# A change to a kernel

A Trainium2 kernel in Tile for eight cores. Each change is traced through the code before it is run; then its result is given, and at the end why.

## The inputs

From the reference program:

~~~python
kernel_name = 'mk_adaln_d1_jaxref_r8_74aec2'
_drawn_inputs = setup_float32
def setup_float32(seed: int=0):
    np.random.seed(seed)
    _w = jnp.asarray
    def _L0_attn_setup():
        import jax, jax.numpy as jnp
        import numpy as np
        B, T, E, H = (4, 256, 128, 16)
        S = E // H
        key = jax.random.key(0)
        ks = jax.random.split(key, 4)
        x = jax.random.normal(ks[0], (B, T, E), dtype=jnp.float32)
        Wk = jax.random.normal(ks[1], (E, E), dtype=jnp.float32) * E ** (-0.5)
        Wq = jax.random.normal(ks[2], (E, E), dtype=jnp.float32) * E ** (-0.5)
        Wo = jax.random.normal(ks[3], (E, E), dtype=jnp.float32) * E ** (-0.5)
        bo = jnp.zeros((E,), dtype=jnp.float32)
        return {'x': x, 'Wk': Wk, 'Wq': Wq, 'Wo': Wo, 'bo': bo}
    _L0_attn_in = _L0_attn_setup()
    def _L0_ffn_setup():
        import jax, jax.numpy as jnp
        import numpy as np
        TOP_K = 2
        key = jax.random.key(0)
        ks = jax.random.split(key, 6)
        B, T, H, E, F = (2, 256, 128, 8, 512)
        s = 0.02
        return {'hidden_states': jax.random.normal(ks[0], (B, T, H), dtype=jnp.float32), 'router_w': jax.random.normal(ks[1], (E, H), dtype=jnp.float32) * s, 'w1': jax.random.normal(ks[2], (E, F, H), dtype=jnp.float32) * s, 'b1': jax.random.normal(ks[3], (E, F), dtype=jnp.float32) * s, 'w2': jax.random.normal(ks[4], (E, H, F), dtype=jnp.float32) * s, 'b2': jax.random.normal(ks[5], (E, H), dtype=jnp.float32) * s}
    _L0_ffn_in = _L0_ffn_setup()
    _L0_c = _w((lambda *s: np.random.randn(*s).astype(np.float32) * 0.05)(4, 128))
    _L0_wmod = _w((lambda *s: np.random.randn(*s).astype(np.float32) * 0.05)(128, 6 * 128) * 128 ** (-0.5))
    _d = {'L0_attn_x': _L0_attn_in['x'], 'L0_attn_Wk': _L0_attn_in['Wk'], 'L0_attn_Wq': _L0_attn_in['Wq'], 'L0_attn_Wo': _L0_attn_in['Wo'], 'L0_attn_bo': _L0_attn_in['bo'], 'L0_ffn_router_w': _L0_ffn_in['router_w'], 'L0_ffn_w1': _L0_ffn_in['w1'], 'L0_ffn_b1': _L0_ffn_in['b1'], 'L0_ffn_w2': _L0_ffn_in['w2'], 'L0_ffn_b2': _L0_ffn_in['b2'], 'L0_c': _L0_c, 'L0_wmod': _L0_wmod}
    _x0 = _d['L0_attn_x']
    _d['L0_attn_x'] = jax.random.normal(jax.random.fold_in(jax.random.key(0), 1), (4, 512, 128), dtype=_x0.dtype)
    del _x0
    return _d
def setup_float32(seed=0):
    import zlib
    import numpy as np
    out = dict(_drawn_inputs(seed))
    spreads = {'L0_attn_bo': (0.0, 0.323)}
    factors = {'L0_attn_Wk': 4.654,
     'L0_ffn_router_w': 6.347,
     'L0_ffn_w1': 6.049,
     'L0_ffn_b1': 8.0,
     'L0_ffn_w2': 5.951,
     'L0_ffn_b2': 8.0}
    for name, (base, spread) in spreads.items():
        noise = np.random.default_rng([zlib.crc32(name.encode()), seed]).standard_normal(out[name].shape)
        drawn = base * np.exp(spread * noise) if base else spread * noise
        out[name] = jnp.asarray(drawn.astype(out[name].dtype))
    for name, factor in factors.items():
        out[name] = (out[name] * factor).astype(out[name].dtype)
    return out
def setup_inputs():
    return {k: jnp.asarray(v).astype(jnp.bfloat16) for k, v in setup_float32(0).items()}
~~~

## The kernel

This version passes the check below.

~~~python
import ml_dtypes
import numpy as np
from concourse import mybir
import concourse.bass as bass
A = mybir.ActivationFunctionType
O = mybir.AluOpType
BF = mybir.dt.bfloat16
F32 = mybir.dt.float32
SCALE = 128.0 ** -0.5
EPS = 1e-5
SAFE = 70.0
FOLDS = (2, 3, 4, 6, 7, 9, 11, 12)
I32 = mybir.dt.int32
def input_shard_spec():
    return {
        "L0_attn_x": (("core_a", "core_b"), None, None),
        "L0_c": (("core_a", "core_b"), None),
    }
def _constants():
    k = np.zeros((128, 276), np.float32)
    k[:, 0:128] = np.eye(128)
    k[:, 128:256] = np.eye(128)
    k[0, 128:256] = -1.0
    p = np.arange(128)
    for j in range(4):
        k[:, 256 + j] = (p // 8) % 4 == j
    for h in range(16):
        k[:, 260 + h] = p // 8 == h
    return k.astype(ml_dtypes.bfloat16)
def kernel(tc, ins, outs):
    nc = tc.nc
    out = outs[0]
    with (
        tc.sbuf_pool(name="const", bufs=1) as cp,
        tc.sbuf_pool(name="work", bufs=2) as wp,
        tc.psum_pool(name="big", bufs=2) as bigp,
        tc.psum_pool(name="accp", bufs=2) as accp,
        tc.psum_pool(name="misc", bufs=2) as mp,
    ):
        c_col = cp.tile([128, 1], BF, name="c_col")
        nc.scalar.dma_start(out=c_col[:], in_=ins["L0_c"][:, :].rearrange("o d -> d o"))
        x_sb = cp.tile([128, 4, 128], BF, name="x_sb")
        nc.sync.dma_start(
            out=x_sb[:].rearrange("p (h j) d -> p h j d", h=2),
            in_=ins["L0_attn_x"][0].rearrange("(h p j) d -> p h j d", h=2, j=2),
        )
        wmod = cp.tile([128, 768], BF, name="wmod")
        nc.scalar.dma_start(out=wmod[:], in_=ins["L0_wmod"][:, :])
        kf = cp.tile([128, 276], BF, name="kf")
        ktab = nc.inline_tensor(_constants(), name="ktab")
        nc.sync.dma_start(out=kf[:], in_=ktab[:])
        wk = cp.tile([128, 128], BF, name="wk")
        nc.sync.dma_start(out=wk[:], in_=ins["L0_attn_Wk"][:, :])
        wq = cp.tile([128, 128], BF, name="wq")
        nc.sync.dma_start(out=wq[:], in_=ins["L0_attn_Wq"][:, :])
        w1t = cp.tile([128, 4096], BF, name="w1t")
        nc.sync.dma_start_transpose(w1t[:], ins["L0_ffn_w1"].rearrange("e f h -> (e f) h"))
        w2t = cp.tile([128, 4, 1024], BF, name="w2t")
        nc.sync.dma_start_transpose(w2t[:], ins["L0_ffn_w2"].rearrange("e h f -> (e h) f"))
        wo = cp.tile([128, 128], BF, name="wo")
        nc.sync.dma_start(out=wo[:], in_=ins["L0_attn_Wo"][:, :])
        bo = cp.tile([1, 128], BF, name="bo")
        nc.sync.dma_start(out=bo[:], in_=ins["L0_attn_bo"][:].rearrange("(o d) -> o d", o=1))
        rwT = cp.tile([128, 8], BF, name="rwT")
        nc.sync.dma_start(out=rwT[:], in_=ins["L0_ffn_router_w"][:, :].rearrange("e d -> d e"))
        b2 = cp.tile([8, 128], BF, name="b2")
        nc.sync.dma_start(out=b2[:], in_=ins["L0_ffn_b2"][:, :])
        btile = cp.tile([128, 4096], BF, name="btile")
        nc.gpsimd.memset(btile[:, 0:2048].bitcast(F32), 0.0)
        c_neg = cp.tile([128, 1], F32, name="cn")
        cn_ins = nc.gpsimd.tensor_scalar(c_neg[:], c_col[:], -1.0, 80.0, O.mult, O.min)
        with tc.issue_after(cn_ins.ins):
            nc.gpsimd.memset(btile[:, 2048:4096].bitcast(F32), 0.0)
        b1row = ins["L0_ffn_b1"][:, :].rearrange("(o e) f -> o (e f)", o=1)
        nc.scalar.dma_start(out=btile[0:1, 0:2048], in_=b1row[:, 0:2048])
        nc.gpsimd.dma_start(out=btile[0:1, 2048:4096], in_=b1row[:, 2048:4096])
        pid = nc.tensor.partition_id()
        pid_ins = nc.cur_bb.bb.instructions[-1]
        hb = pid % 2
        zw = cp.tile([128, 512], BF, name="zw")
        nc.vector.memset(zw[:], 0.0)
        with tc.issue_after(pid_ins):
            warm = bigp.tile([128, 512], F32, name="warm", tag="big")
            for _ in range(8):
                wm = nc.tensor.matmul(warm[:], zw[:, 0:128], zw[:], start=True, stop=True)
        nc.scalar.preload_act_table_set("natural_log_exp_and_others")
        kz = [cp.tile([128, 4, 256], BF, name=f"kz{u}") for u in range(2)]
        for u in range(2):
            nc.vector.memset(kz[u][:], 0.0)
        ones = cp.tile([128, 128], BF, name="ones")
        nc.vector.memset(ones[:], 1.0)
        bog = cp.tile([128, 128], BF, name="bog")
        nc.gpsimd.memset(bog[:], 0.0)
        b2g = cp.tile([128, 128], BF, name="b2g")
        nc.gpsimd.memset(b2g[:], 0.0)
        gtb = [cp.tile([128, 128], BF, name=f"gtb{X}") for X in range(2)]
        for X in range(2):
            nc.gpsimd.memset(gtb[X][:], 0.0)
        epst = cp.tile([128, 1], F32, name="epst")
        nc.vector.memset(epst[:], EPS)
        mhalf = cp.tile([128, 1], F32, name="mhalf")
        nc.vector.memset(mhalf[:], -0.5)
        ebase = cp.tile([128, 1], F32, name="ebase")
        nc.vector.memset(ebase[:], float(np.e))
        zs = cp.tile([128, 1], F32, name="zs")
        nc.vector.memset(zs[:], 1.0)
        nc.vector.memset(zs[0:1, :], 0.0)
        zb = cp.tile([128, 1], F32, name="zb")
        nc.vector.memset(zb[:], 0.0)
        nc.vector.memset(zb[0:1, :], 1.0)
        vaug = cp.tile([128, 4, 16, 9], BF, name="vaug")
        nc.gpsimd.memset(vaug[:, :, :, 8:9], 1.0)
        ident = kf[:, 0:128]
        mask4 = kf[:, 256:260]
        ec = cp.tile([128, 1], F32, name="ec")
        ec_ins = nc.scalar.activation(ec[:], c_neg[:], A.Exp)
        nc.vector.tensor_scalar_add(ec[:], ec[:], 1.0)
        scf = cp.tile([128, 1], F32, name="scf")
        sc = cp.tile([128, 1], BF, name="sc")
        nc.vector.reciprocal(ec[:], ec[:])
        sc_ins = nc.vector.tensor_tensor(sc[:], c_col[:], ec[:], O.mult)
        nc.gpsimd.tensor_tensor(scf[:], c_col[:], ec[:], O.mult)
        scr = cp.tile([128, 1], F32, name="scr")
        nc.gpsimd.tensor_tensor(scr[:], scf[:], sc[:], O.subtract)
        sc2 = cp.tile([128, 1], BF, name="sc2")
        nc.gpsimd.tensor_copy(sc2[:], scr[:])
        scr2 = cp.tile([128, 1], F32, name="scr2")
        nc.gpsimd.tensor_tensor(scr2[:], scr[:], sc2[:], O.subtract)
        scb = cp.tile([128, 3, 128], BF, name="scb")
        nc.gpsimd.tensor_copy(scb[:, 0], sc[:].to_broadcast([128, 128]))
        nc.gpsimd.tensor_copy(scb[:, 1], sc2[:].to_broadcast([128, 128]))
        nc.gpsimd.tensor_copy(scb[:, 2], scr2[:].to_broadcast([128, 128]))
        modc = cp.tile([128, 4], F32, name="modc")
        with tc.issue_after(wm.ins):
            ps_mod = mp.tile([128, 4], F32, name="ps_mod", tag="misc")
            for i, s in enumerate((0, 3, 1, 4)):
                nc.tensor.matmul(ps_mod[:, i:i + 1], wmod[:, 128 * s:128 * s + 128], sc[:], start=True, stop=True)
        nc.scalar.activation(modc[:, 0:2], ps_mod[:, 0:2], A.Copy)
        nc.scalar.activation(modc[:, 2:4], ps_mod[:, 2:4], A.Copy, bias=1.0)
        sa, sb, ca1, cb1 = (modc[:, i:i + 1] for i in range(4))
        st = cp.tile([128, 4, 6], F32, name="st")
        mv = cp.tile([128, 4, 2], F32, name="mv")
        for t in range(4):
            nc.vector.bn_stats(st[:, t, :], x_sb[:, t, :])
        for t in range(4):
            nc.vector.bn_aggr(mv[:, t, :], st[:, t, :])
        rs = cp.tile([128, 4], F32, name="rs")
        with tc.issue_after(ec_ins.ins):
            nc.scalar.activation(rs[:], mv[:, :, 1], A.Ln, bias=epst[:])
        nc.scalar.activation(rs[:], rs[:], A.Exp, scale=-0.5)
        nmr = cp.tile([128, 4], F32, name="nmr")
        xn = cp.tile([128, 4, 128], BF, name="xn")
        hT = cp.tile([128, 512], BF, name="hT")
        with tc.issue_after(sc_ins.ins):
            nc.vector.scalar_tensor_tensor(nmr[:], mv[:, :, 0], -1.0, rs[:], O.mult, O.mult)
            for t in range(3):
                nc.vector.tensor_scalar(xn[:, t, :], x_sb[:, t, :], mv[:, t, 0:1], rs[:, t:t + 1], O.subtract, O.mult)
        nc.scalar.activation(xn[:, 3, :], x_sb[:, 3, :], A.Identity, bias=nmr[:, 3:4], scale=rs[:, 3:4])
        for u in range(2):
            ps_t = bigp.tile([128, 256], BF, name="ps_t", tag="big")
            for v in range(2):
                tr = nc.tensor.transpose(ps_t[:, 128 * v:128 * v + 128], xn[:, 2 * u + v, :], ident)
            if u == 1:
                nc.scalar.activation(hT[:, 256:512], ps_t[:], A.Identity, bias=sa, scale=ca1)
            else:
                nc.vector.tensor_scalar(hT[:, 0:256], ps_t[:], ca1, sa, O.mult, O.add)
        ps_k = [mp.tile([128, 256], F32, name=f"ps_k{u}", tag="misc") for u in range(2)]
        ps_v = accp.tile([128, 512], F32, name="ps_v", tag="acc")
        ps_qg = accp.tile([128, 512], F32, name="ps_qg", tag="acc")
        ps_q, ps_g = ps_qg[:, 0:256], ps_qg[:, 256:512]
        with tc.issue_after(tr.ins):
            for _ in range(3):
                nc.tensor.matmul(ps_v[:, 0:256], zw[:, 0:128], zw[:, 0:256], start=True, stop=True, skip_group_check=True)
            nc.tensor.matmul(ps_k[0][:], wk[:], hT[:, 0:256], start=True, stop=True)
        nc.tensor.matmul(ps_q, wq[:], hT[:, bass.ds(hb * 256, 256)], start=True, stop=True, skip_group_check=True)
        nc.tensor.matmul(ps_k[1][:], wk[:], hT[:, 256:512], start=True, stop=True)
        kT = cp.tile([128, 512], BF, name="kT")
        qbd = cp.tile([128, 2, 4, 128], BF, name="qbd")
        def qmask(X):
            return nc.vector.tensor_tensor(
                qbd[:, X], ps_q[:, 128 * X:128 * X + 128].unsqueeze(1).to_broadcast([128, 4, 128]),
                mask4.unsqueeze(2).to_broadcast([128, 4, 128]), O.mult)
        for g in range(2):
            nc.scalar.copy(kz[0][32 * g:32 * g + 32, g, :], ps_k[0][32 * g:32 * g + 32, :])
        nc.scalar.copy(kT[64:128, 0:256], ps_k[0][64:128, :])
        q0 = qmask(0)
        for i, w in enumerate((wmod[:, 256:384], wmod[:, 640:768])):
            for k in range(3):
                nc.tensor.matmul(ps_g[:, 128 * i:128 * i + 128], scb[:, k], w, start=(k == 0), stop=(k == 2),
                                 skip_group_check=True)
        for t in range(4):
            nc.tensor.matmul(ps_v[:, 128 * t:128 * t + 128], hT[:, 128 * t:128 * t + 128], wk[:], start=True, stop=True,
                             skip_group_check=True)
        with tc.issue_after(q0.ins):
            nc.vector.tensor_copy(kT[:, 256:512], ps_k[1][:])
            for g in range(2):
                nc.vector.tensor_copy(kz[1][32 * g:32 * g + 32, g, :], kT[32 * g:32 * g + 32, 256:512])
            va = nc.vector.tensor_copy(vaug[:, :, :, 0:8], ps_v[:].rearrange("p (t h s) -> p t h s", t=4, h=16))
        for u in range(2):
            for g in range(2, 4):
                nc.gpsimd.tensor_copy(kz[u][32 * g:32 * g + 32, g, :], kT[32 * g:32 * g + 32, 256 * u:256 * u + 256])
        with tc.issue_after(va.ins):
            qabs = cp.tile([128, 1], F32, name="qabs")
            nc.vector.tensor_reduce(qabs[:], ps_q, mybir.AxisListType.X, O.max, apply_absolute_value=True)
            qmask(1)
        ksq = cp.tile([128, 64, 8], BF, name="ksq")
        nc.vector.tensor_tensor(ksq[:], vaug[:, :, :, 0:8].rearrange("p t h s -> p (t h) s"),
                                vaug[:, :, :, 0:8].rearrange("p t h s -> p (t h) s"), O.mult)
        kn = cp.tile([128, 64], F32, name="kn")
        nc.vector.tensor_reduce(kn[:], ksq[:], mybir.AxisListType.X, O.add)
        kq = cp.tile([128, 2], F32, name="kq")
        nc.vector.tensor_reduce(kq[:, 0:1], kn[:], mybir.AxisListType.X, O.max)
        nc.vector.tensor_tensor(kq[:, 1:2], qabs[:], qabs[:], O.mult)
        kqb = cp.tile([128, 2, 128], BF, name="kqb")
        kqb_ins = nc.vector.tensor_copy(kqb[:], kq[:].unsqueeze(2).to_broadcast([128, 2, 128]))
        fin = {}
        lm = cp.tile([128, 128], BF, name="lm")
        nc.gpsimd.tensor_scalar(lm[:], kf[:, 128:256], cb1, None, O.mult)
        nc.gpsimd.tensor_copy(lm[:, 0:1], sb)
        tc.mark_branch_hint_location("guard", hint="LikelyTaken", engines=[mybir.EngineType.Pool])
        gab = cp.tile([128, 2, 128], F32, name="gab")
        gs = cp.tile([128, 2, 128], F32, name="gs")
        wog = cp.tile([128, 128], BF, name="wog")
        gbb = cp.tile([128, 128], BF, name="gbb")
        w2g = cp.tile([128, 4, 8, 128], BF, name="w2g")
        every = [cp.tile([128, 8, 128], BF, name=f"every{X}") for X in range(2)]
        def fold_w2(e):
            for hf in range(2):
                last = nc.gpsimd.tensor_tensor(w2g[:, 2 * hf:2 * hf + 2, e], w2t[:, 2 * hf:2 * hf + 2, 128 * e:128 * e + 128],
                                        gbb[:].unsqueeze(1).to_broadcast([128, 2, 128]), O.mult)
            return last
        w1f = cp.tile([128, 4096], BF, name="w1f")
        rwf = cp.tile([128, 8], BF, name="rwf")
        def fold_router():
            pw = mp.tile([128, 8], F32, name="pwr", tag="misc")
            nc.tensor.matmul(pw[:], lm[:], rwT[:], start=True, stop=True)
            nc.vector.tensor_copy(rwf[:], pw[:])
        def fold_w1(e):
            pw = mp.tile([128, 512], F32, name="pw", tag="misc")
            nc.tensor.matmul(pw[:], lm[:], w1t[:, 512 * e:512 * e + 512], start=True, stop=True)
            nc.vector.tensor_tensor(w1f[:, 512 * e:512 * e + 512], pw[:], btile[:, 512 * e:512 * e + 512], O.add)
        def modulate():
            pg = ps_g[:, 0:256].rearrange("p (a d) -> p a d", a=2)
            nc.vector.tensor_scalar(gs[:], pg, 0.0, 2.0, O.is_ge, O.mult)
            nc.vector.tensor_scalar_add(gs[:], gs[:], -1.0)
            nc.vector.tensor_tensor(gab[:], pg, gs[:], O.mult)
            nc.vector.scalar_tensor_tensor(gab[:], gab[:], 0.25, gs[:], O.max, O.mult)
            nc.gpsimd.tensor_tensor(wog[:], wo[:], gab[:, 0, :], O.mult)
            nc.gpsimd.tensor_tensor(bog[0:1, :], bo[:], gab[0:1, 0, :], O.mult)
            nc.gpsimd.tensor_copy(gbb[:], gab[:, 1, :])
            nc.gpsimd.tensor_tensor(b2g[0:8, :], b2[:], gab[0:8, 1, :], O.mult)
            for e in (4, 5):
                fin["w2"] = fold_w2(e)
        guard = cp.tile([128, 128], I32, name="guard")
        safe = cp.tile([128, 2, 16, 8], BF, name="safe")
        nc.gpsimd.memset(safe[:], 0.0)
        kd = tc.dram_tile([128, 512], BF, name="kd")
        qd = tc.dram_tile([2, 128, 128], BF, name="qd")
        def bound(after):
            pf = mp.tile([128, 144], F32, name="pf", tag="misc")
            with tc.issue_after(after.ins):
                nc.tensor.matmul(pf[:, 0:128], kqb[:, 0], ident, start=True, stop=True, skip_group_check=True)
            nc.tensor.matmul(pf[:, 128:144], kqb[:, 1], kf[:, 260:276], start=True, stop=True, skip_group_check=True)
            kq2 = cp.tile([128, 2], F32, name="kq2")
            nc.vector.tensor_reduce(kq2[:, 0:1], pf[:, 0:128], mybir.AxisListType.X, O.max)
            nc.vector.tensor_reduce(kq2[:, 1:2], pf[:, 128:144], mybir.AxisListType.X, O.max)
            nc.vector.tensor_scalar(guard[:], kq2[:, 0:1].to_broadcast([128, 128]), kq2[:, 1:2], (SAFE / SCALE) ** 2,
                                    O.mult, O.is_gt)
        def fallback():
            with tc.issue_after(fin["w2"].ins):
                flag = nc.values_load(guard[0:1, 0:1], engines=[mybir.EngineType.Pool], min_val=0, max_val=1)
            fin["flag"] = nc.cur_bb.bb.instructions[-1]
            with tc.If(flag != 0, preferred_fallthrough_block=True, label="guard"):
                gp = nc.gpsimd
                for g in range(4):
                    for u in range(2):
                        gp.dma_start(out=kd[32 * g:32 * g + 32, 256 * u:256 * u + 256], in_=kz[u][32 * g:32 * g + 32, g, :])
                for X in range(2):
                    for h in range(16):
                        gp.dma_start(out=qd[X, 8 * h:8 * h + 8, :], in_=qbd[8 * h:8 * h + 8, X, h % 4, :])
                qt = cp.tile([128, 2, 128], BF, name="qt")
                for X in range(2):
                    for r in range(8):
                        gp.dma_start(out=qt[:, X, 16 * r:16 * r + 16],
                                     in_=qd[X, 16 * r:16 * r + 16, :].rearrange("e q -> q e"))
                kb = cp.tile([128, 2, 8, 512], BF, name="kb")
                pr = cp.tile([128, 2, 9, 512], F32, name="prod")
                sm = cp.tile([128, 2, 512], F32, name="sm")
                mt = cp.tile([128, 2, 256], F32, name="mt")
                md = cp.tile([128, 2, 256], F32, name="md")
                sl = cp.tile([128, 2, 1], F32, name="sl")
                cst = cp.tile([128, 2], F32, name="cst")
                gp.memset(cst[:, 0:1], float(np.exp(SCALE)))
                gp.memset(cst[:, 1:2], -1.0)
                for hg in range(8):
                    gp.dma_start(out=kb[:].rearrange("p h s t -> p (h s t)"),
                                 in_=kd[16 * hg:16 * hg + 16, :].rearrange("(o e) t -> o (e t)", o=1).to_broadcast([128, 8192]))
                    for X in range(2):
                        qs = qt[:, X, 16 * hg:16 * hg + 16].rearrange("p (h s) -> p h s", h=2)
                        for h in range(2):
                            gp.tensor_tensor(pr[:, h, 0:8], kb[:, h], qs[:, h].unsqueeze(2).to_broadcast([128, 8, 512]), O.mult)
                        gp.tensor_tensor(pr[:, :, 0:4], pr[:, :, 0:4], pr[:, :, 4:8], O.add)
                        gp.tensor_tensor(pr[:, :, 0:2], pr[:, :, 0:2], pr[:, :, 2:4], O.add)
                        gp.tensor_tensor(sm[:], pr[:, :, 0], pr[:, :, 1], O.add)
                        w, src = 256, sm
                        while w:
                            lo, hi, df = src[:, :, 0:w], src[:, :, w:2 * w], md[:, :, 0:w]
                            gp.tensor_tensor(df, lo, hi, O.subtract)
                            gp.tensor_scalar(df, df, 0.0, None, O.max)
                            gp.tensor_tensor(mt[:, :, 0:w], df, hi, O.add)
                            w, src = w // 2, mt
                        gp.tensor_tensor(sm[:], sm[:], mt[:, :, 0:1].to_broadcast([128, 2, 512]), O.subtract)
                        gp.tensor_tensor(pr[:, :, 8], cst[:, 0:1].unsqueeze(1).to_broadcast([128, 2, 512]), sm[:], O.pow)
                        for h in range(2):
                            gp.tensor_tensor(pr[:, h, 0:8], kb[:, h], pr[:, h, 8:9].to_broadcast([128, 8, 512]), O.mult)
                        w = 256
                        while w:
                            gp.tensor_tensor(pr[:, :, :, 0:w], pr[:, :, :, 0:w], pr[:, :, :, w:2 * w], O.add)
                            w //= 2
                        gp.tensor_tensor(sl[:], pr[:, :, 8, 0:1], cst[:, 1:2].unsqueeze(1).to_broadcast([128, 2, 1]), O.pow)
                        gp.tensor_tensor(safe[:, X, 2 * hg:2 * hg + 2], pr[:, :, 0:8, 0], sl[:].to_broadcast([128, 2, 8]), O.mult)
        accs = {}
        def scores(n):
            X, hp, T = n // 8, n // 4 % 2, n % 4
            ps = bigp.tile([128, 1024], F32, name="ps_s", tag="big")
            for gi in range(2):
                last = nc.tensor.matmul(ps[:, 512 * gi:512 * gi + 512], kz[T // 2][:, 2 * hp + gi, 128 * (T % 2):128 * (T % 2) + 128],
                                        qbd[:, X].rearrange("p j q -> p (j q)"), start=True, stop=True)
            return ps, last
        def expo(ps):
            P = wp.tile([128, 8, 128], BF, name="P", tag="P", bufs=3)
            ei = nc.scalar.activation(P[:].rearrange("p h q -> p (h q)"), ps[:], A.Exp, scale=SCALE)
            return P, ei
        def pv(n, P):
            X, hp, T = n // 8, n // 4 % 2, n % 4
            if n % 8 == 0:
                accs[X] = accp.tile([128, 144], F32, name="acc", tag="acc")
                nc.tensor.matmul(accs[X][:], zw[:, 0:128], zw[:, 0:144], start=True, stop=True, skip_group_check=True)
            for i in range(8):
                h = 8 * hp + i
                nc.tensor.matmul(accs[X][:, 9 * h:9 * h + 9], P[:, i, :], vaug[:, T, h, :], start=False,
                                 stop=(T == 3), skip_group_check=True)
        def post(X, acc):
            a3 = acc[:].rearrange("p (h s) -> p h s", s=9)
            rec = wp.tile([128, 16, 1], F32, name="rec", tag="rec")
            nc.vector.reciprocal(rec[:], a3[:, :, 8:9])
            on = wp.tile([128, 16, 8], BF, name="on", tag="on")
            nc.vector.tensor_tensor(on[:], a3[:, :, 0:8], rec[:].to_broadcast([128, 16, 8]), O.mult)
            preds[X] = nc.vector.copy_predicated(on[:].rearrange("p h s -> p (h s)"), guard[:], safe[:, X].rearrange("p h s -> p (h s)"))
            pt = mp.tile([128, 128], BF, name="pt", tag="misc")
            nc.tensor.transpose(pt[:], on[:].rearrange("p h s -> p (h s)"), ident)
            oT = wp.tile([128, 128], BF, name="oT", tag="oT")
            nc.vector.tensor_copy(oT[:], pt[:])
            px = mp.tile([128, 128], F32, name="px", tag="misc")
            nc.tensor.matmul(px[:], ident, x_sb[:].rearrange("p t d -> p (t d)")[:, bass.ds(hb * 256 + 128 * X, 128)], start=True, stop=False)
            nc.tensor.matmul(px[:], ones[:], bog[:], start=False, stop=False)
            nc.tensor.matmul(px[:], oT[:], wog[:], start=False, stop=True)
            s2 = wp.tile([128, 6], F32, name="s2", tag="s2")
            m2 = wp.tile([128, 2], F32, name="m2", tag="m2")
            nc.vector.bn_stats(s2[:], px[:])
            nc.vector.bn_aggr(m2[:], s2[:])
            r2 = wp.tile([128, 1], F32, name="r2", tag="r2")
            ve = wp.tile([128, 1], F32, name="ve", tag="ve")
            nc.vector.tensor_scalar_add(ve[:], m2[:, 1:2], EPS)
            pows[X] = nc.gpsimd.tensor_tensor(r2[:], ve[:], mhalf[:], O.pow)
            x1 = cp.tile([128, 128], F32, name=f"x1_{X}")
            nc.vector.tensor_copy(x1[:], px[:])
            xn2 = wp.tile([128, 128], BF, name="xn2", tag="xn2")
            nc.vector.tensor_scalar(xn2[:], x1[:], m2[:, 0:1], r2[:], O.subtract, O.mult)
            return x1, xn2
        def post2(X, xn2, after):
            pt2 = mp.tile([128, 128], BF, name="pt2", tag="misc")
            with tc.issue_after(after.ins):
                nc.tensor.transpose(pt2[:], xn2[:], ident)
            zT = cp.tile([128, 128], BF, name=f"zT_{X}")
            nc.vector.tensor_scalar(zT[:], pt2[:], zs[:], zb[:], O.mult, O.add)
            return (zT,)
        def route(X, zT):
            pr = mp.tile([128, 8], F32, name="pr", tag="misc")
            nc.tensor.matmul(pr[:], zT[:], rwf[:], start=True, stop=True)
            lg = cp.tile([128, 16], F32, name=f"lg{X}")
            nc.vector.tensor_copy(lg[:, 0:8], pr[:])
            nc.vector.max(lg[:, 8:16], lg[:, 0:8])
            dd = cp.tile([128, 1], F32, name=f"dd{X}")
            nc.vector.tensor_tensor(dd[:], lg[:, 9:10], lg[:, 8:9], O.subtract)
            ex = cp.tile([128, 1], F32, name=f"ex{X}")
            pows[f"ex{X}"] = nc.gpsimd.tensor_tensor(ex[:], ebase[:], dd[:], O.pow)
            mk = cp.tile([128, 2, 8], F32, name=f"mk{X}")
            nc.vector.tensor_scalar(mk[:, 0], lg[:, 0:8], lg[:, 8:9], None, O.is_ge)
            nc.vector.scalar_tensor_tensor(mk[:, 1], lg[:, 0:8], lg[:, 9:10], mk[:, 0], O.is_ge, O.subtract)
            return ex, mk
        def gate(X, ex, mk):
            th = wp.tile([128, 1], F32, name="th", tag="th")
            with tc.issue_after(preds[1].ins):
                nc.vector.tensor_scalar_add(th[:], ex[:], 1.0)
            gt = cp.tile([128, 8], F32, name=f"gate_{X}")
            nc.vector.scalar_tensor_tensor(gt[:], mk[:, 1], ex[:], mk[:, 0], O.mult, O.add)
            nc.vector.reciprocal(th[:], th[:])
            nc.vector.tensor_scalar(gt[:], gt[:], th[:], None, O.mult)
            return gt
        def bias2(X):
            nc.gpsimd.tensor_copy(gtb[X][:, 0:8], gates[X][:])
            pgt = mp.tile([128, 128], BF, name="pgt", tag="misc")
            nc.tensor.transpose(pgt[:], gtb[X][:], ident)
            gtT = wp.tile([128, 128], BF, name="gtT", tag="gtT")
            nc.vector.tensor_copy(gtT[:], pgt[:])
            pb = mp.tile([128, 128], F32, name="pb", tag="misc")
            nc.tensor.matmul(pb[:], gtT[:], b2g[:], start=True, stop=True)
            nc.vector.tensor_tensor(posts[X][0][:], posts[X][0][:], pb[:], O.add)
        posts, gates, pows, preds = {}, {}, {}, {}
        mine = [cp.tile([128, 128], BF, name=f"mine{X}") for X in range(2)]
        def hidden(k):
            X, ep = k // 4, k % 4
            ph = bigp.tile([128, 2, 4, 128], F32, name="ph", tag="big")
            for i in range(2):
                e = 2 * ep + i
                for j in range(4):
                    last = nc.tensor.matmul(ph[:, i, j, :], w1f[:, e * 512 + j * 128:e * 512 + j * 128 + 128], posts[X][1][:],
                                     start=True, stop=True)
            return ph, last
        def gelu(k, ph):
            g = wp.tile([128, 2, 4, 128], BF, name="g", tag="g", bufs=3)
            for i in ((slice(0, 1), slice(1, 2)) if k == 7 else (slice(0, 2),)):
                gi = nc.scalar.activation(g[:, i].rearrange("p i j t -> p (i j t)"),
                                          ph[:, i].rearrange("p i j t -> p (i j t)"), A.Gelu)
            return g, gi
        def down(k, g):
            X, ep = k // 4, k % 4
            y0, gt = posts[X][0], gates[X]
            if ep == 0:
                mix[X] = cp.tile([128, 128], F32, name=f"mix{X}")
            ym = mix[X]
            py = accp.tile([128, 2, 128], F32, name="py", tag="acc")
            for i in range(2):
                e = 2 * ep + i
                for j in range(4):
                    nc.tensor.matmul(py[:, i], g[:, i, j, :], w2g[:, j, e, :] if e >= 4 else w2t[:, j, 128 * e:128 * e + 128], start=(j == 0), stop=(j == 3), skip_group_check=True)
            for i in range(2):
                e = 2 * ep + i
                if e == 0:
                    nc.vector.tensor_scalar(ym[:], py[:, i], gt[:, e:e + 1], None, O.mult)
                    continue
                src = ym if e < 4 else y0
                dst = mine[X] if e == 7 else src
                nc.vector.scalar_tensor_tensor(dst[:], py[:, i], gt[:, e:e + 1], src[:], O.mult, O.add)
            if ep == 1:
                eng = nc.gpsimd if X == 0 else nc.vector
                eng.tensor_tensor(ym[:], ym[:], gab[:, 1, :], O.mult)
                eng.tensor_tensor(y0[:], y0[:], ym[:], O.add)
        mix = {}
        ss = {0: scores(0), 1: scores(1)}
        rr = {}
        for n in range(16):
            P, ei = expo(ss[n][0])
            if n + 2 < 16:
                ss[n + 2] = scores(n + 2)
            pv(n, P)
            if n == 1:
                modulate()
                bound(ss[2][1])
            if n == 2:
                fallback()
                with tc.issue_after(fin["flag"]):
                    for X in range(2):
                        nc.gpsimd.tensor_copy(every[X][0:1, 0, 0:1], b2g[0:1, 0:1])
            if n in FOLDS:
                fold_w1(FOLDS.index(n))
            if n == 8:
                fold_router()
            if n == 9:
                x1, xn2 = post(0, accs[0])
                with tc.issue_after(pows[0].ins):
                    fold_w2(6)
            if n == 13:
                posts[0] = (x1, *post2(0, xn2, ss[14][1]))
                rr[0] = route(0, posts[0][1])
                with tc.issue_after(pows["ex0"].ins):
                    fold_w2(7)
        hh = {0: hidden(0), 1: hidden(1)}
        with tc.issue_after(hh[1][1].ins):
            warm2 = accp.tile([128, 512], F32, name="warm2", tag="acc")
            for _ in range(2):
                nc.tensor.matmul(warm2[:], zw[:, 0:128], zw[:], start=True, stop=True)
        x1, xn2 = post(1, accs[1])
        gates[0] = gate(0, *rr[0])
        for k in range(8):
            g, gi = gelu(k, hh[k][0])
            if k + 2 < 8:
                hh[k + 2] = hidden(k + 2)
            if k == 1:
                posts[1] = (x1, *post2(1, xn2, hh[3][1]))
            if k == 2:
                bias2(0)
                rr[1] = route(1, posts[1][1])
            if k == 3:
                gates[1] = gate(1, *rr[1])
            if k == 5:
                bias2(1)
            down(k, g)
        dst = out[:, :, :].rearrange("b (h p j) d -> j p (b h) d", h=2, j=2)
        with tc.collective(replica_groups=[list(range(8))], shared_outs=[every[0][:], every[1][:]], sems=2) as cc:
            for X in range(2):
                cc.remote_dma_broadcast_einops(every[X][:], mine[X][:], remote_sem=cc.sems[X],
                                               repeat="R p f -> S p R f")
            for X in range(2):
                cc.wait_inc(cc.sems[X], 16, acquire=[every[X][:]])
        for X in range(2):
            nc.sync.dma_start(out=dst[X], in_=every[X][:])
~~~

## The check

Each version is built for the chip and then run in the instruction-level simulator with its race detector on. The run must end, and the outputs must be finite and agree with the reference within bounds. A version can fail by a data race, a semaphore race, a deadlock, NaN or inf, wrong values, a read of memory that it has not written, or a refusal by the build. The simulator fills memory that was never written with NaN and refuses most reads of bytes that still belong to an earlier tile. Tile gives a tile its slot at its first write; tiles of one tag take their slots in the order in which the code first writes them, while other ready work may be reordered; a deadlock over slots is found when the kernel is built. The race detector takes semaphore waits and drains, with what follows from them, as order. Queue order serves between TensorE's matmuls and transposes, except in the row-tile case below; on another engine it does not order a compute instruction's write after an earlier compute instruction's read, whatever the distance. It also counts as data races, when nothing orders them, two engines on one PSUM bank and 32-partition quadrant, reads included; two matmuls from different row tiles of one tiling mode into one bank and quadrant; and two Pool instructions in which different Q7 cores both read or both write the same 16 partitions, the cores being counted from each operand's start partition. A wait on an engine's compute instruction covers its earlier compute instructions. Most reads of SBUF or PSUM bytes last written under another tensor's name are refused, padding included.

## Change 1, to the kernel above

~~~diff
--- before.py
+++ after.py
@@ -184,13 +184,6 @@
             nc.scalar.copy(kz[0][32 * g:32 * g + 32, g, :], ps_k[0][32 * g:32 * g + 32, :])
         nc.scalar.copy(kT[64:128, 0:256], ps_k[0][64:128, :])
         q0 = qmask(0)
-        for i, w in enumerate((wmod[:, 256:384], wmod[:, 640:768])):
-            for k in range(3):
-                nc.tensor.matmul(ps_g[:, 128 * i:128 * i + 128], scb[:, k], w, start=(k == 0), stop=(k == 2),
-                                 skip_group_check=True)
-        for t in range(4):
-            nc.tensor.matmul(ps_v[:, 128 * t:128 * t + 128], hT[:, 128 * t:128 * t + 128], wk[:], start=True, stop=True,
-                             skip_group_check=True)
         with tc.issue_after(q0.ins):
             nc.vector.tensor_copy(kT[:, 256:512], ps_k[1][:])
             for g in range(2):
@@ -230,11 +223,12 @@
                                         gbb[:].unsqueeze(1).to_broadcast([128, 2, 128]), O.mult)
             return last
         w1f = cp.tile([128, 4096], BF, name="w1f")
-        rwf = cp.tile([128, 8], BF, name="rwf")
+        rwf = cp.tile([128, 2, 8], BF, name="rwf")
         def fold_router():
             pw = mp.tile([128, 8], F32, name="pwr", tag="misc")
             nc.tensor.matmul(pw[:], lm[:], rwT[:], start=True, stop=True)
-            nc.vector.tensor_copy(rwf[:], pw[:])
+            nc.vector.tensor_copy(rwf[:, 0], pw[:])
+            nc.vector.tensor_tensor(rwf[:, 1], pw[:], rwf[:, 0], O.subtract)
         def fold_w1(e):
             pw = mp.tile([128, 512], F32, name="pw", tag="misc")
             nc.tensor.matmul(pw[:], lm[:], w1t[:, 512 * e:512 * e + 512], start=True, stop=True)
@@ -377,7 +371,8 @@
             return (zT,)
         def route(X, zT):
             pr = mp.tile([128, 8], F32, name="pr", tag="misc")
-            nc.tensor.matmul(pr[:], zT[:], rwf[:], start=True, stop=True)
+            for u in range(2):
+                nc.tensor.matmul(pr[:], zT[:], rwf[:, u], start=(u == 0), stop=(u == 1))
             lg = cp.tile([128, 16], F32, name=f"lg{X}")
             nc.vector.tensor_copy(lg[:, 0:8], pr[:])
             nc.vector.max(lg[:, 8:16], lg[:, 0:8])
@@ -450,6 +445,11 @@
         mix = {}
         ss = {0: scores(0), 1: scores(1)}
         rr = {}
+        with tc.issue_after(ss[1][1].ins):
+            for i, w in enumerate((wmod[:, 256:384], wmod[:, 640:768])):
+                for k in range(3):
+                    nc.tensor.matmul(ps_g[:, 128 * i:128 * i + 128], scb[:, k], w, start=(k == 0), stop=(k == 2),
+                                     skip_group_check=True)
         for n in range(16):
             P, ei = expo(ss[n][0])
             if n + 2 < 16:
~~~

### Trace

1. The diff, hunk by hunk.
   - Hunk 1 removes two TensorE loops after `q0 = qmask(0)`: six matmuls into `ps_g` (columns 256:512 of `ps_qg`, tag "acc") and four matmuls `ps_v[:, 128 * t:128 * t + 128]` from `hT` and `wk` (`ps_v`, tag "acc").
   - Hunk 2 makes `rwf` [128, 2, 8] BF. `fold_router` writes plane 0 as a rounded copy and plane 1 as the remainder `pw - rwf[:, 0]`.
   - Hunk 3 makes `route` run two matmuls into `pr`, over `rwf[:, 0]` and `rwf[:, 1]`.
   - Hunk 4 adds six matmuls into `ps_g` after `scores(1)`, under `issue_after(ss[1][1].ins)`.

2. Line balance. Hunk 1 goes from 13 lines to 6, so seven lines leave: three for `ps_g`, two for `ps_v` and the two `skip_group_check=True)` continuations. Hunk 4 goes from 6 to 11, so five lines arrive: the `with`, two `for` lines and the two lines of the matmul call. These name `ps_g` only. The offsets of the hunks between them (230 to 223, 377 to 371, 450 to 445) agree with no other insertion.

3. Hunk 2, operands. `nc.vector.tensor_tensor(rwf[:, 1], pw[:], rwf[:, 0], O.subtract)` has one input in PSUM and one in SBUF. The Trainium skill's PSUM page allows a VectorE instruction at most one tensor input from PSUM, so this is legal. All operands start at partition 0, so no quadrant mismatch arises. The output is bf16 in SBUF. `rwf[:, 0]` is written by the instruction before it, and Tile tracks that read-after-write. The growth is 16 bytes per partition.

4. Hunk 3, the accumulation. For u = 0, `start=True` overwrites `pr`; for u = 1, `start=False` adds onto the same eight columns and `stop=True` ends the group. Both use K = 128 and M = 128, one bank and no row tiling, and nothing else opens a group in that misc slot meanwhile. `rwf` is complete at n = 8 and first read at n = 13. The result is the router product with a finer weight, so nothing is lost here.

5. Hunk 4, does moving `ps_g` create a cycle? The bank of `ps_qg` is read by `qmask(0)`, by the `qabs` reduce and by `qmask(1)`, all of which now precede the `ps_g` matmuls in code. Those VectorE reads need `ps_q`, `q0` and `va`, none of which needs `ps_g`. The matmuls also need `scb`, which GpSimd writes from `sc` early on. `modulate()` at n = 1 reads `ps_g` after hunk 4 in code order. `scores(0)` needs `kz[0]` and `qbd[:, 0]`, not the gates. The edge to `ss[1][1]` is on TensorE itself and points backwards in code. No loop of waits appears.

6. The same bank, slots and bits. `start=True` clears written-bits for the whole bank in the quadrants written, so those of `ps_q` are cleared too, but only bits go and no later matmul accumulates into `ps_q`. "acc" has two slots: `ps_v` takes one and `ps_qg` the other. `accs[0]` at `pv(0)` follows the release of `ps_v` after `va`, and `accs[1]` at n = 8 follows the release of `ps_qg` after `modulate`. That order still works.

7. Removed block: who now writes `ps_v`? The writers left are the three warm-up matmuls, `nc.tensor.matmul(ps_v[:, 0:256], zw[:, 0:128], zw[:, 0:256], start=True, stop=True, ...)`. They store zeros in columns 0:256, bytes 0 to 1023 of the bank. No remaining line writes columns 256:512, bytes 1024 to 2047.

8. Who reads it? `va = nc.vector.tensor_copy(vaug[:, :, :, 0:8], ps_v[:].rearrange("p (t h s) -> p t h s", t=4, h=16))` reads all 512 columns. By token tile: t = 0 reads columns 0:128 (zero), t = 1 reads 128:256 (zero), t = 2 reads 256:384 (no writer), t = 3 reads 384:512 (no writer).

9. Could an earlier tile have filled columns 256:512? `ps_v` is the first tile of tag "acc" to be written, in its own pool. By banks: "big" has two slots of 4 KiB (`ps_s` is 1024 fp32), so four banks; "accp" has two; "misc" has two. The eight banks are all taken by pools open together, so `warm` in "big" never shares bytes with `ps_v`. A `start=True` matmul over 256 columns clears bits across the bank but writes no data outside its output. Columns 256:512 are therefore never written before `va`.

10. Could `va` go unused or be covered by another write? `vaug` receives only the ones column (8:9) and this copy. It feeds `ksq`, `kn`, `kq`, the guard, and every per-head `pv` matmul. So the read is on the main path, with no branch around it. Even where columns are written the value tensor is zero, so attention would be wrong in any case.

11. How this shows itself. The simulator's fill of unwritten memory is NaN, so the columns that `va` reads for t = 2 and 3 hold NaN. The cause, met first, is the read of never-written PSUM by `va`. Wrong finite values from the zero half would come only later.

12. Weighing. The `rwf` split and the delayed gate matmuls close as sound. The loss of the four `ps_v` matmuls is certain on every schedule, since no other instruction writes those 256 columns. The forecast is a failure at `va`, as a read of memory never written, with NaN as the nearest alternative label.

Verdict before the run: it reads memory that it has not written, or goes out of bounds (chance of passing: 2 in 100).

### Result

The version read memory that it had not written, or went out of bounds.

~~~text
concourse.bass_interp.WorkerFailure: Worker process crashed during simulation: 1 (exit code 1), 2 (exit code 1), 3 (exit code 1), 4 (exit code 1), 5 (exit code 1), 6 (exit code 1), 7 (exit code 1), 8 (exit code 1)
Worker 1 raised RuntimeError: Attempt to read data for psum tensor ps_v_239 (id: 7) accessed memory that's partially uninitialized
(The other workers' errors are in this exception's `raised`, and on stderr.)
~~~

## Trying a fix

Steps 7 to 9 found this fault. The message's ps_v_239 is the tile `ps_v`, which is "partially uninitialized" because only columns 0:256 of 512 are written before `va`. The removed `for t in range(4)` loop set it off, and its four matmuls have to return before `va`.

~~~diff
--- before.py
+++ after.py
@@ -185,4 +185,7 @@
         nc.scalar.copy(kT[64:128, 0:256], ps_k[0][64:128, :])
         q0 = qmask(0)
+        for t in range(4):
+            nc.tensor.matmul(ps_v[:, 128 * t:128 * t + 128], hT[:, 128 * t:128 * t + 128], wk[:], start=True, stop=True,
+                             skip_group_check=True)
         with tc.issue_after(q0.ins):
             nc.vector.tensor_copy(kT[:, 256:512], ps_k[1][:])
~~~

The four matmuls write columns 0:512 of `ps_v` before `va`, with the true values, so both the unwritten half and the zero half are cured. The delayed `ps_g` matmuls and the split `rwf` stay. They were never reached by a full run, and the remaining risk is slot order in tag "acc" or a bank wait around `ps_qg`. Both slots have releases that precede their next use, so a pass is likely. Chance of passing: 92 in 100.

The patched version passed the check.

The pass confirms that the missing writes were the fault; the patched version was not run on a chip. The patch cures it, since `va` again copies real values from all 512 columns, and adds no order beyond what the data need. It gives up nothing of the `rwf` split or the later `ps_g` matmuls, though no run tested either alone. Directly after the `ps_k[1]` matmul would serve too.

## Why change 1 failed

The deciding rule, that memory must be written before it is read, is the check's. Before the change the removed loop kept it, overwriting the warm-up zeros and filling all four planes.

A chip would be harmed too. By the code, the value columns for t = 0 and t = 1 would be zeros; the others would be whatever PSUM held, since by the Trainium skill's PSUM page its data persist from one execute to the next within a process.

The trace in hindsight. The forecast was right, and by the real cause. Steps 7 and 8 decided it, and step 9's bank count holds: 4 for "big", 2 for "accp" and 2 for "misc" make 8, so no earlier tile filled those columns.

The result settles the label that step 12 left open: the refused read came first, before any NaN was reported. The patched version keeps the `rwf` split and the `ps_g` matmuls after `ss[1][1]`, and its pass agrees with steps 3 to 6, which found them sound.

To carry over. When a change moves one of two adjacent matmul loops, check that the other loop survives, and list for each PSUM tile the columns still written against the columns that its later readers take; a warm-up matmul into part of the tile does not fill the rest.
